# Three attention blocks and a GELU feed-forward block with layer norms

A Trainium2 kernel in raw Bass, and a series of changes to it. Each change is traced through the code, then its result is given.

Raw engine programs run three attention phases (`L0`, `self_attn`, `cross1`) over 8 batches, then `Ffn` over 4 steps of 2 batches, and each engine walks its own loop with first and last steps peeled. In `Ffn`, the sync engine loads `m.f_x` and stores `m.f_xo`, PE transposes and multiplies into `m.ps_scores` and `m.ps_acc`, and Activation applies GELU. Vector splits operands into high and low parts, adds the residual into `m.f_y` and normalises it, while Pool prepares the residual `m.f_r`, computes `m.f_rstd` and applies gamma and beta into `m.f_xo`. All buffers are fixed allocations, so every handoff is ordered by a counting semaphore that compute raises by 1 and a DMA by 16. The wait values are computed from the step index, so each loop must raise a semaphore exactly as often as its readers count.

## The inputs

The reference program's inputs, by name, type and shape:

~~~text
x: float32 [8, 256, 256]
ctx_1024: float32 [8, 256, 256]
mask_BxS_bf1: bool [8, 256]
L0_xattn_Wv: float32 [256, 256]
L0_xattn_bv: float32 [256]
L0_xattn_Wk: float32 [256, 256]
L0_xattn_bk: float32 [256]
L0_xattn_Wq: float32 [256, 256]
L0_xattn_bq: float32 [256]
L0_xattn_Wo: float32 [256, 256]
L0_xattn_bo: float32 [256]
L0_xattn_gamma: float32 [256]
L0_xattn_beta: float32 [256]
L1_xattn_sa_wq: float32 [256, 256]
L1_xattn_sa_wk: float32 [256, 256]
L1_xattn_sa_wv: float32 [256, 256]
L1_xattn_sa_wo: float32 [256, 256]
L1_xattn_ca_wq: float32 [256, 256]
L1_xattn_ca_wk: float32 [256, 256]
L1_xattn_ca_wv: float32 [256, 256]
L1_xattn_ca_wo: float32 [256, 256]
L1_xattn_w1: float32 [256, 1024]
L1_xattn_b1: float32 [1024]
L1_xattn_w2: float32 [1024, 256]
L1_xattn_b2: float32 [256]
L1_xattn_g1: float32 [256]
L1_xattn_be1: float32 [256]
L1_xattn_g2: float32 [256]
L1_xattn_be2: float32 [256]
L1_xattn_g3: float32 [256]
L1_xattn_be3: float32 [256]
~~~

## The kernel

This version passes the check below. Parts that the changes do not touch are left out, as marked.

~~~python
from contextlib import ExitStack
import numpy as np
import concourse.bass as bass
from concourse import mybir
F32 = mybir.dt.float32
F32R = mybir.dt.float32r
BF16 = mybir.dt.bfloat16
U8 = mybir.dt.uint8
ACT = mybir.ActivationFunctionType
ALU = mybir.AluOpType
AX_X = mybir.AxisListType.X
P = 128
B, S, D = 8, 256, 256
H = 16
DH = D // H
FF = 4 * D
T = S // P
KT = D // P
SCALE = float(DH) ** -0.5
Q_PARTS = (0, 0, 0, 1, 1, 2)
K_PARTS = (0, 1, 2, 0, 1, 0)
ROWS = DH * len(Q_PARTS)
MAX_ROW = ROWS
NPART = 3
QUADS = H // 4
CLIP_LO, CLIP_HI = float(np.exp(np.float32(-50.0))), float(np.exp(np.float32(50.0)))
def over_batch(engine, step, loop_from=2):
    for b in range(loop_from):
        step(b, b % 2, b == 0, False)
    with engine.Fori(0, (B - 4) // 2) as pair:
        for j in range(2):
            step(pair * 2 + (loop_from + j), (loop_from + j) % 2, False, False)
    for b in range(loop_from + B - 4, B):
        step(b, b % 2, False, b == B - 1)
def after(engine, sem, value):
    if not isinstance(value, int) or value > 0:
        engine.wait_ge(sem, value)
def reached(engine, seen, sem, value):
    if not isinstance(value, int) or value > 0:
        engine.wait_ge(sem, value)
        engine.sem_inc(seen, 1)
class Chain:
    def __init__(self, engine, sem):
        self.engine, self.sem = engine, sem
    def start(self, done):
        self.done = done
    def link(self, ins):
        self.done = self.done + 1
        ins.then_inc(self.sem, 1)
        self.engine.wait_ge(self.sem, self.done)
class Attention:
    def __init__(self, prev, name, q_src, kv_src, out, w, l0=False, masked=False, eps=1e-5):
        self.name, self.q_src, self.kv_src, self.out, self.w = name, q_src, kv_src, out, w
        self.l0 = l0
        self.masked, self.eps = masked, eps
        self.loads, self.loaded = [], None
        self.own_kv = kv_src is None
        self.prev, self.next = prev, None
        self.jobs = ["x"] + ([] if self.own_kv else ["c"]) + ["q", "k", "v"]
        self.last_T = "x" if self.own_kv else "c"
        self.heads = 1 if l0 else 2
        self.units = H // self.heads
        self.norm_steps = 4 if masked else 2
        self.ahead = 2 if l0 else 1
        if prev is None:
            self.g0 = self.front0 = self.scores0 = self.norm0 = self.c0 = self.clip0 = 0
        else:
            prev.next = self
            self.g0 = prev.g(B)
            self.front0, self.scores0 = prev.front(B), prev.scores(B)
            self.norm0, self.c0, self.clip0 = prev.norm(B), prev.c(B), prev.clip(B)
    def all_loaded(self, engine):
        engine.wait_ge(self.loaded, 16 * len(self.loads))
    def g(self, b):
        return b + self.g0
    def front(self, b):
        return b * len(self.jobs) + self.front0
    def at(self, b, job):
        return self.front(b) + self.jobs.index(job) + 1
    def scores(self, b):
        return b * self.units + self.scores0
    def clip(self, b):
        return b * (0 if self.l0 else self.units) + self.clip0
    def c(self, b):
        return b * (0 if self.own_kv else 1) + self.c0
    def norm(self, b):
        return b * (2 * self.norm_steps) + self.norm0
def attention(nc, m, phases, first_needed, now, ffn):
    L0, self_attn, cross1 = phases
    NTAIL = 4
    NM = T * H // 2
    PACK = 16 * len(Q_PARTS)
    with ExitStack() as ctx:
        def sem(n):
            return ctx.enter_context(nc.semaphore(n))
        x_in, c_in, r_in = sem("x_in"), sem("c_in"), sem("r_in")
        first_in, now_in = sem("first_in"), sem("now_in")
        for group in phases + [ffn]:
            group.loaded = sem("loaded_" + group.name)
        mask_in = sem("mask_in")
        ident_filled, ident_ready = sem("ident_filled"), sem("ident_ready")
        consts_ready, ones_ready, mask_ready = sem("consts_ready"), sem("ones_ready"), sem("mask_ready")
        front_full, front_free = sem("front_full"), sem("front_free")
        tail_full, tail_free = sem("tail_full"), sem("tail_free")
        scores_full, exp_done, clip_done = sem("scores_full"), sem("exp_done"), sem("clip_done")
        max_full, max_done, max_parts = sem("max_full"), sem("max_done"), sem("max_parts")
        maxT_full, maxT_out, max_packed = sem("maxT_full"), sem("maxT_out"), sem("max_packed")
        acc_full, acc_out = sem("acc_full"), sem("acc_out")
        part_h, part_r, part_m, part_l = sem("part_h"), sem("part_r"), sem("part_m"), sem("part_l")
        q_packed, k_packed = sem("q_packed"), sem("k_packed")
        norm_done, resid_ready = sem("norm_done"), sem("resid_ready")
        y_done, var_done, rstd_done = sem("y_done"), sem("var_done"), sem("rstd_done")
        xn_done, xo_done, x_stored = sem("xn_done"), sem("xo_done"), sem("x_stored")
        dve_norm, dve_max, dve_tail, pool_tail = (sem("dve_norm"), sem("dve_max"), sem("dve_tail"),
                                                  sem("pool_tail"))
        stats_seen, load_seen = sem("stats_seen"), sem("load_seen")
        ffn.semaphores(sem)
        block = ctx.enter_context(nc.Block())
        def tok(dram, b):
            return dram[bass.ds(b, 1)].rearrange("a (t p) d -> p (a t) d", p=P)
        def front_target(ph, b, last):
            if last:
                return (ph.next, 0) if ph.next else None
            if ph.l0 and isinstance(b, int) and b + 2 >= B:
                return None
            return ph, b + ph.ahead
        def target_parity(ph, par, last):
            if last:
                return 0
            return par if ph.l0 else 1 - par
        def tail_target(ph, b, first):
            if first:
                return (ph.prev, B - 1) if ph.prev else None
            return ph, b - 1
        @block.sync
        def _(sp):
            def load_inputs(ph, b):
                if ph.prev:
                    after(sp, x_stored, ph.prev.g(b) * 16 + 16)
                    sp.sem_inc(load_seen, 1)
                sp.dma_start(m.xin[:], tok(ph.q_src, b)).then_inc(x_in, 16)
                if not ph.own_kv:
                    sp.dma_start(m.cin[:], tok(ph.kv_src, b)).then_inc(c_in, 16)
            def pack(ph, b, packed, parts, groups, first_part, packed_sem):
                for part, made in enumerate((part_h, part_m, part_l)):
                    reached(sp, load_seen, made, ph.g(b) * 2 + first_part)
                    for g in range(len(groups)):
                        if groups[g] == part:
                            sp.dma_start(packed[g * DH:(g + 1) * DH],
                                         parts[:, part]).then_inc(packed_sem, 16)
            def pack_q_k(ph, b, par):
                pack(ph, b, m.qp[par], m.qs, Q_PARTS, 1, q_packed)
                pack(ph, b, m.kp[par], m.ks, K_PARTS, 2, k_packed)
            def load_residual(ph, b):
                reached(sp, load_seen, y_done, ph.g(b))
                sp.dma_start(m.rin[:], tok(ph.q_src, b)).then_inc(r_in, 16)
            def store_x(ph, b):
                reached(sp, load_seen, xo_done, ph.g(b) + 1)
                sp.dma_start(tok(ph.out, b), m.xo[:]).then_inc(x_stored, 16)
            load_inputs(L0, 0)
            for tile, dram in first_needed:
# ... lines 162 to 164 left out
            sp.dma_start(*m.mask_load).then_inc(mask_in, 16)
            reached(sp, load_seen, front_full, L0.at(0, "c"))
            load_inputs(L0, 1)
            pack_q_k(L0, 0, 0)
            reached(sp, load_seen, front_full, L0.at(1, "c"))
            load_inputs(L0, 2)
            pack_q_k(L0, 1, 1)
            def load_weights(group):
                for tile, dram in group.loads:
                    sp.dma_start(tile, dram).then_inc(group.loaded, 16)
            def step_l0(ph, b, par, first, last):
                front = front_target(ph, b, last)
                if front:
                    reached(sp, load_seen, front_full, front[0].at(front[1], front[0].last_T))
                if last:
                    load_inputs(ph.next, 1)
# ... lines 181 to 197 left out
            def pack_max(b, par):
                sp.dma_start(m.qp[par][MAX_ROW:MAX_ROW + NPART], m.maxT[:]).then_inc(max_packed, 16)
# ... lines 200 to 231 left out
        def _(pe):
            def mm(out, lhsT, rhs, k=0, n=1):
                return nc.tensor.matmul(out, lhsT, rhs, start=(k == 0), stop=(k == n - 1))
            def front_bank(ph, b, job):
                after(pe, front_free, ph.at(b, job) - 1)
            def transposes(ph, b, job):
                src = m.xin if job == "x" else m.cin
                front_bank(ph, b, job)
                pe.wait_ge(*((x_in, ph.g(b) * 16 + 16) if job == "x" else (c_in, ph.c(b) * 16 + 16)))
                for t in range(T):
                    for k in range(KT):
                        last = nc.tensor.transpose(m.ps_front[:, k * S + t * P:k * S + (t + 1) * P],
                                                   src[:, t, k * P:(k + 1) * P], m.ident_f[:])
                last.then_inc(front_full, 1)
            def transpose_inputs(ph, b):
                transposes(ph, b, "x")
                if not ph.own_kv:
                    transposes(ph, b, "c")
            def project_qk(ph, b, job):
                front_bank(ph, b, job)
                srcT = m.xT if job == "q" or ph.own_kv else m.cT
                for mt in range(KT):
                    for k in range(KT):
                        last = mm(m.ps_front[:, mt * S:(mt + 1) * S],
                                  ph.w[job][:, k, mt * P:(mt + 1) * P], srcT[:, k, :], k, KT)
                last.then_inc(front_full, 1)
            def project_v(ph, b):
                front_bank(ph, b, "v")
                srcT = m.xT if ph.own_kv else m.cT
                for t in range(T):
                    for k in range(KT):
                        last = mm(m.ps_front[:, t * D:(t + 1) * D], srcT[:, k, t * P:(t + 1) * P],
                                  ph.w["v"][:, k, :], k, KT)
                last.then_inc(front_full, 1)
# ... lines 266 to 292 left out
            def transpose_max(b):
                pe.wait_ge(max_parts, b + 1)
                out = m.ps_scores[:, 2, 0:P].bitcast(BF16)
                for t in range(T):
                    last = nc.tensor.transpose(out[:, t * P:(t + 1) * P],
                                               m.mparts[:, t].rearrange("p c h -> p (c h)"), m.ident_b[:])
                last.then_inc(maxT_full, 1)
            def attend(ph, b, par, quad):
# ... lines 301 to 304 left out
                if quad == 0:
                    pe.wait_ge(front_free, ph.at(b, "v"))
                after(pe, acc_out, ph.g(b) * QUADS + quad - 1)
                for kt in range(T):
# ... lines 309 to 312 left out
            def tail_bank(ph, b, i):
                after(pe, tail_free, ph.g(b) * NTAIL + i)
            def context_rows(ph, b, half):
                tail_bank(ph, b, half)
                pe.wait_ge(acc_out, ph.g(b) * QUADS + 2 * half + 2)
                for t in range(T):
                    for q2 in range(2):
                        at = (t * 2 + q2) * P
                        last = nc.tensor.transpose(m.ps_tail[:, at:at + P],
                                                   m.acc[:, 2 * half + q2, t * P:(t + 1) * P], m.ident_f[:])
                last.then_inc(tail_full, 1)
            def context_back(ph, b):
                tail_bank(ph, b, 2)
                pe.wait_ge(norm_done, ph.g(b) * 2 + 2)
                for t in range(T):
                    for k in range(KT):
                        last = nc.tensor.transpose(m.ps_tail[:, k * S + t * P:k * S + (t + 1) * P],
                                                   m.ctx[:, t, k * P:(k + 1) * P], m.ident_f[:])
                last.then_inc(tail_full, 1)
            def project_out(ph, b):
                tail_bank(ph, b, 3)
                for t in range(T):
                    for k in range(KT):
                        last = mm(m.ps_tail[:, t * D:(t + 1) * D], m.ctxT[:, k, t * P:(t + 1) * P],
                                  ph.w["o"][:, k, :], k, KT)
                last.then_inc(tail_full, 1)
            pe.wait_ge(ident_ready, 1)
            transpose_inputs(L0, 0)
            pe.wait_ge(first_in, 16 * len(first_needed))
            for b in range(2):
                if b:
                    transpose_inputs(L0, b)
                project_qk(L0, b, "q")
                if b == 0:
                    pe.wait_ge(now_in, 16 * len(now))
                project_qk(L0, b, "k")
                if b == 0:
# ... lines 350 to 356 left out
                def maxima(*units):
                    for u in units if not last else ():
                        max_scores(b + 1, 1 - par, u)
                def heads(*units):
                    for u in units:
                        scores(ph, b, par, u)
# ... lines 363 to 467 left out
        def _(act):
            def evac_T(ph, b, job):
                act.wait_ge(front_full, ph.at(b, job))
                dst = m.xT if job == "x" else m.cT
                nc.scalar.copy(dst[:].rearrange("p k n -> p (k n)"), m.ps_front[:]).then_inc(front_free, 1)
            def high_part(ph, b, job):
                parts, packed = (m.qs, q_packed) if job == "q" else (m.ks, k_packed)
                act.wait_ge(front_full, ph.at(b, job))
                after(act, packed, ph.g(b) * PACK)
                if ph.l0:
# ... lines 478 to 483 left out
            def evac_v(ph, b, par):
                act.wait_ge(front_full, ph.at(b, "v"))
                nc.scalar.copy(m.vaug[par][:, :, :, 0:DH],
                               m.ps_front[:].rearrange("p (t h d) -> p t h d", t=T, h=H)).then_inc(front_free, 1)
            def exp(ph, b, u):
                act.wait_ge(scores_full, ph.scores(b) + u + 1)
                quad, at = u * ph.heads // 4, u * ph.heads % 4
                after(act, acc_full, ph.g(b) * QUADS + quad - 1)
                bank = (u % 2) * ph.heads
                out = m.probs[quad % 2][:, at:at + ph.heads].rearrange("p h t n -> p h (t n)")
                nc.scalar.activation(out, m.ps_scores[:, bank:bank + ph.heads, :], ACT.Exp,
                                     scale=SCALE).then_inc(exp_done, 1)
            def evac_acc(ph, b, quad):
                act.wait_ge(acc_full, ph.g(b) * QUADS + quad + 1)
                after(act, tail_full, ph.g(b) * NTAIL - NTAIL + 1 + quad // 2)
                nc.scalar.copy(m.acc[:, quad, :], m.ps_acc[:, quad % 2, 0:S]).then_inc(acc_out, 1)
            def evac_ctxT(ph, b):
                act.wait_ge(tail_full, ph.g(b) * NTAIL + 3)
                nc.scalar.copy(m.ctxT[:].rearrange("p k n -> p (k n)"), m.ps_tail[:]).then_inc(tail_free, 1)
            def evac_maxT(b):
                act.wait_ge(maxT_full, b + 1)
                after(act, max_packed, b * 16)
                nc.scalar.copy(m.maxT[:], m.ps_scores[:, 2, 0:P].bitcast(BF16)[0:NPART * H, :]
                               ).then_inc(maxT_out, 1)
            def evac_inputs(ph, b):
                evac_T(ph, b, "x")
                if not ph.own_kv:
                    evac_T(ph, b, "c")
            for b in range(2):
                evac_inputs(L0, b)
                if b == 0:
                    act.wait_ge(first_in, 16 * len(first_needed))
                high_part(L0, b, "q")
                if b == 0:
                    act.wait_ge(now_in, 16 * len(now))
                high_part(L0, b, "k")
            evac_maxT(0)
# ... lines 521 to 591 left out
        def _(dve):
# ... lines 593 to 617 left out
            def evac_v(ph, b, par):
                dve.wait_ge(front_full, ph.at(b, "v"))
                nc.vector.tensor_tensor(
                    m.vaug[par][:, :, :, 0:DH], m.ps_front[:].rearrange("p (t h d) -> p t h d", t=T, h=H),
                    ph.w["bv"][:].rearrange("p t (h d) -> p t h d", h=H), ALU.add).then_inc(front_free, 1)
            def row_max(b, u):
                dve.wait_ge(max_full, b * NM + u + 1)
                if u == 0:
                    after(dve, max_parts, b)
                t, h0 = u // (H // 2), 2 * (u % (H // 2))
                nc.vector.reduce_max(m.rmax[:, t, h0:h0 + 2],
                                     m.ps_scores[:, 2 + u % 2, :].rearrange("p (h n) -> p h n", h=2),
                                     AX_X).then_inc(max_done, 1)
# ... lines 631 to 639 left out
            def clip(ph, b, u):
                dve.wait_ge(exp_done, ph.scores(b) + u + 1)
                quad, at = u // 2, 2 * (u % 2)
                p = m.probs[quad % 2][:, at:at + 2].rearrange("p h t n -> p (h t n)")
                nc.vector.tensor_scalar(p, p, CLIP_LO, CLIP_HI, ALU.max, ALU.min).then_inc(clip_done, 1)
            def normalise(ph, b, half):
# ... lines 646 to 666 left out
                nc.vector.tensor_tensor(
                    out, rowsT[:, :, :, 0:DH],
                    rden[:].rearrange("p t (h o) -> p t h o", o=1).to_broadcast((P, T, H // 2, DH)),
                    ALU.mult).then_inc(norm_done, 1)
                dve.wait_ge(norm_done, ph.g(b) * 2 + half + 1)
                dve.sem_inc(tail_free, 1)
            def add_and_stats(ph, b):
# ... lines 674 to 680 left out
                nc.vector.tensor_tensor(m.y[:].rearrange("p t d -> p (t d)"), m.ps_tail[:],
                                        m.rin[:].rearrange("p t d -> p (t d)"), ALU.add).then_inc(y_done, 1)
                dve.wait_ge(y_done, ph.g(b) + 1)
                dve.sem_inc(tail_free, 1)
# ... lines 685 to 690 left out
            def scale_rows(ph, b):
                dve.wait_ge(rstd_done, ph.g(b) + 1)
                after(dve, xo_done, ph.g(b))
                for t in range(T):
                    last = nc.vector.tensor_scalar(m.xn[:, t, :], m.y[:, t, :], m.mv[:, t, 0:1],
                                                   m.rstd[:, t:t + 1], ALU.subtract, ALU.mult)
                last.then_inc(xn_done, 1)
            nc.vector.memset(m.neg_half[:], -0.5)
            for eps, tile in m.eps.items():
# ... lines 700 to 707 left out
            dve.wait_ge(mask_ready, 1)
            dve.wait_ge(first_in, 16 * len(first_needed))
            for b in range(2):
                lower_parts(L0, b, "q")
                if b == 0:
                    dve.wait_ge(now_in, 16 * len(now))
                lower_parts(L0, b, "k")
                if b == 0:
# ... lines 716 to 721 left out
                def maxima(start, end):
                    for u in range(start, end) if not last else ():
                        row_max(b + 1, u)
# ... lines 725 to 773 left out
        def _(pool):
            tail = Chain(pool, pool_tail)
            def low_part(ph, b, job):
                parts, i = (m.qs, 0) if job == "q" else (m.ks, 1)
                pool.wait_ge(part_m, ph.g(b) * 2 + i + 1)
                nc.gpsimd.tensor_tensor(parts[:, 2], m.rest[i][:], parts[:, 1], ALU.subtract).then_inc(part_l, 1)
            def rstd(ph, b):
                tail.start(ph.g(b) * 2)
                pool.wait_ge(var_done, ph.g(b) + 1)
                tail.link(nc.gpsimd.tensor_tensor(m.vare[:], m.mv[:, :, 1], m.eps[ph.eps][:, 0:T], ALU.add))
                nc.gpsimd.tensor_tensor(m.rstd[:], m.vare[:], m.neg_half[:, 0:T], ALU.pow).then_inc(rstd_done, 1)
            def affine(ph, b):
                tail.start(ph.g(b) * 2 + 1)
                pool.wait_ge(xn_done, ph.g(b) + 1)
                tail.link(nc.gpsimd.tensor_tensor(m.xg[:], m.xn[:], ph.w["gamma"][:], ALU.mult))
                after(pool, x_stored, ph.g(b) * 16)
                nc.gpsimd.tensor_tensor(m.xo[:], m.xg[:], ph.w["beta"][:], ALU.add).then_inc(xo_done, 1)
            def residual(ph, b):
                pool.wait_ge(r_in, ph.g(b) * 16 + 16)
                nc.gpsimd.tensor_tensor(m.rin[:], m.rin[:], ph.w["bo"][:], ALU.add).then_inc(resid_ready, 1)
            nc.gpsimd.memset(m.ident_f[:], 0.0)
            nc.gpsimd.memset(m.ident_b[:], 0.0).then_inc(ident_filled, 1)
# ... lines 796 to 809 left out
            def step(ph, b, par, first, last):
                front, old = front_target(ph, b, last), tail_target(ph, b, first)
                if front and front[0].l0:
                    low_part(*front, "q")
                    low_part(*front, "k")
                if old:
                    rstd(*old)
                    affine(*old)
                if ph.l0:
                    residual(ph, b)
                for c, at in enumerate((0, 1, B - 2, B - 1)):
                    if ph is self_attn and isinstance(b, int) and b == at:
                        ffn.split_weights(pool, c)
            for ph in phases:
                ph.all_loaded(pool)
                over_batch(pool, lambda *at: step(ph, *at))
            ffn.weights_split(pool)
            ffn.residual(pool, 0)
            rstd(ph, B - 1)
            affine(ph, B - 1)
            ffn.norm(pool)
class Ffn:
    PAIR = 2
    NT = PAIR * T
    FT = FF // P
    NSTEP = B // PAIR
    PASSES = ((0, 0), (0, 1), (1, 0))
    def __init__(self, nc, m, x_src, out, w):
        self.nc, self.m, self.x_src, self.out, self.w = nc, m, x_src, out, w
        self.name, self.loads, self.loaded = "ffn", [], None
    def all_loaded(self, engine):
        engine.wait_ge(self.loaded, 16 * len(self.loads))
    def semaphores(self, sem):
        self.x_in = sem("ffn_x_in")
        self.w_high, self.w_low = sem("ffn_w_high"), sem("ffn_w_low")
        self.xT_full = sem("ffn_xT_full")
        self.x_high, self.x_low = sem("ffn_x_high"), sem("ffn_x_low")
# ... lines 847 to 849 left out
        self.down_done = sem("ffn_down_done")
        self.y_done = sem("ffn_y_done")
        self.resid_ready = sem("ffn_resid_ready")
        self.stats_done = sem("ffn_stats_done")
        self.var_done = sem("ffn_var_done")
        self.vare_done = sem("ffn_vare_done")
        self.rstd_done = sem("ffn_rstd_done")
        self.xn_done = sem("ffn_xn_done")
        self.xg_done = sem("ffn_xg_done")
        self.xo_done = sem("ffn_xo_done")
        self.stored = sem("ffn_stored")
    def steps(self, engine, step):
        step(0, True, False)
        with engine.Fori(1, self.NSTEP - 1) as i:
            step(i, False, False)
        step(self.NSTEP - 1, False, True)
    def tok(self, dram, i):
        return dram[bass.ds(i * self.PAIR, self.PAIR)].rearrange("a (t p) d -> p (a t) d", p=P)
    def split_weights(self, pool, c):
        nc, m = self.nc, self.m
        raw = m.f_staged[c][:].rearrange("p a n -> p (a n)")
        high, low = ((w[:, part, c % 2].rearrange("p a n -> p (a n)") if c >= 2 else w[:, part, c % 2])
                     for w, part in ((m.f_w[c // 2], 0), (m.f_w[c // 2], 1)))
        self.all_loaded(pool)
        nc.gpsimd.tensor_copy(high, raw).then_inc(self.w_high, 1)
        pool.wait_ge(self.w_high, c + 1)
        nc.gpsimd.tensor_tensor(low, raw, high.bitcast(F32), ALU.subtract).then_inc(self.w_low, 1)
    def weights_split(self, engine):
        engine.wait_ge(self.w_low, 4)
    def load(self, sp, seen, i, x_stored, before):
        if isinstance(i, int) and i == 0:
            reached(sp, seen, self.w_low, 4)
        reached(sp, seen, x_stored, (before + i * self.PAIR + self.PAIR) * 16)
        sp.dma_start(self.m.f_x[:], self.tok(self.x_src, i)).then_inc(self.x_in, 16)
    def load_and_store(self, sp, seen, x_stored, before):
        def store(i):
            reached(sp, seen, self.xo_done, i + 1)
            sp.dma_start(self.tok(self.out, i), self.m.f_xo[:]).then_inc(self.stored, 16)
        def step(i, first, last):
            if not first:
                store(i - 1)
            if not last:
                reached(sp, seen, self.xT_full, i * self.PAIR + self.PAIR)
                reached(sp, seen, self.resid_ready, i + 1)
                self.load(sp, seen, i + 1, x_stored, before)
        self.steps(sp, step)
        store(self.NSTEP - 1)
        reached(sp, seen, self.stored, 16 * self.NSTEP)
    def transposes(self, pe, i):
        nc, m = self.nc, self.m
        pe.wait_ge(self.x_in, i * 16 + 16)
        for a in range(self.PAIR):
            for t in range(T):
                for k in range(KT):
                    last = nc.tensor.transpose(m.ps_scores[:, a, k * S + t * P:k * S + (t + 1) * P],
                                               m.f_x[:, a * T + t, k * P:(k + 1) * P], m.ident_f[:])
            last.then_inc(self.xT_full, 1)
    def up(self, pe, i, f, first):
        m = self.m
        if f == 0:
            pe.wait_ge(self.x_low, i * self.PAIR + self.PAIR)
        if not (first and f < 2):
            pe.wait_ge(self.gelu_done, i * self.FT + f - 1)
        products = [(k, wp, xp) for k in range(KT) for wp, xp in self.PASSES]
        for n, (k, wp, xp) in enumerate(products):
            mm = self.nc.tensor.matmul(m.ps_scores[:, 2 + f % 2, :], m.f_w1[:, wp, k, f * P:(f + 1) * P],
                                       m.f_xT[:, xp, k, :], start=(n == 0), stop=(n == len(products) - 1))
        mm.then_inc(self.up_full, 1)
    def down(self, pe, i, f, first):
        m = self.m
        pe.wait_ge(self.h_low, i * self.FT + f + 1)
        if f == 0 and not first:
            pe.wait_ge(self.y_done, i * self.PAIR)
        for t in range(self.NT):
            for n, (hp, wp) in enumerate(self.PASSES):
                first_of_bank, last_of_bank = (t % T, n) == (0, 0), (t % T, n) == (T - 1, len(self.PASSES) - 1)
                mm = self.nc.tensor.matmul(m.ps_acc[:, t // T, (t % T) * D:(t % T + 1) * D],
                                           m.f_h[:, hp, f % 2, t * P:(t + 1) * P], m.f_w2[:, wp, f // 4, f % 4, :],
                                           start=(f == 0 and first_of_bank), stop=(f == self.FT - 1 and last_of_bank))
        mm.then_inc(self.down_done, 1)
    def products(self, pe):
        def step(i, first, last):
            for f in range(1 if not first else self.FT, self.FT):
                if f == 1:
                    self.up(pe, i, 0, False)
                if f == self.FT - 1 and not last:
                    self.transposes(pe, i + 1)
                self.up(pe, i, f, False)
                self.down(pe, i, f - 1, False)
            if first:
                self.transposes(pe, 1)
            self.down(pe, i, self.FT - 1, first)
        self.steps(pe, step)
    def evac_x(self, act, i):
        nc, m = self.nc, self.m
        for a in range(self.PAIR):
            act.wait_ge(self.xT_full, i * self.PAIR + a + 1)
            if a == 0 and not (isinstance(i, int) and i == 0):
                act.wait_ge(self.up_full, i * self.FT)
            nc.scalar.copy(m.f_xT[:, 0, :, a * S:(a + 1) * S],
                           m.ps_scores[:, a, :].rearrange("p (k n) -> p k n", k=KT)).then_inc(self.x_high, 1)
    def gelu(self, act, i, f, first):
        m = self.m
        act.wait_ge(self.up_full, i * self.FT + f + 1)
        if not (first and f < 2):
            act.wait_ge(self.h_low, i * self.FT + f - 1)
        self.nc.scalar.activation(m.f_g[:, f % 2, :], m.ps_scores[:, 2 + f % 2, :], ACT.Gelu,
                                  bias=self.w["b1"][:, f:f + 1]).then_inc(self.gelu_done, 1)
    def gelus(self, act):
        def step(i, first, last):
            if not first:
                for f in range(self.FT):
                    self.gelu(act, i, f, False)
            if not last:
                self.evac_x(act, i + 1)
        self.steps(act, step)
    def low_x(self, dve, i):
        nc, m = self.nc, self.m
        for a in range(self.PAIR):
            dve.wait_ge(self.x_high, i * self.PAIR + a + 1)
            at = slice(a * S, (a + 1) * S)
            nc.vector.tensor_tensor(m.f_xT[:, 1, :, at], m.ps_scores[:, a, :].rearrange("p (k n) -> p k n", k=KT),
                                    m.f_xT[:, 0, :, at].bitcast(F32), ALU.subtract).then_inc(self.x_low, 1)
    def split_h(self, dve, i, f, first):
        nc, m = self.nc, self.m
        dve.wait_ge(self.gelu_done, i * self.FT + f + 1)
        if not (first and f < 2):
            dve.wait_ge(self.down_done, i * self.FT + f - 1)
        high, low = m.f_h[:, 0, f % 2, :], m.f_h[:, 1, f % 2, :]
        nc.vector.tensor_copy(high, m.f_g[:, f % 2, :]).then_inc(self.h_high, 1)
        dve.wait_ge(self.h_high, i * self.FT + f + 1)
        nc.vector.tensor_tensor(low, m.f_g[:, f % 2, :], high.bitcast(F32), ALU.subtract).then_inc(self.h_low, 1)
    def add_residual(self, dve, i, first):
        nc, m = self.nc, self.m
        dve.wait_ge(self.down_done, i * self.FT + self.FT)
        dve.wait_ge(self.resid_ready, i + 1)
        if not first:
            dve.wait_ge(self.xo_done, i)
        for a in range(self.PAIR):
            nc.vector.tensor_tensor(m.f_y[:, a * T:(a + 1) * T].rearrange("p t d -> p (t d)"), m.ps_acc[:, a, :],
                                    m.f_r[:, a * T:(a + 1) * T].rearrange("p t d -> p (t d)"),
                                    ALU.add).then_inc(self.y_done, 1)
    def stats(self, dve, seen, i):
        nc, m = self.nc, self.m
        dve.wait_ge(self.y_done, i * self.PAIR + self.PAIR)
        for t in range(self.NT):
            last = nc.vector.bn_stats(m.f_stats[:, t, :], m.f_y[:, t, :])
        last.then_inc(self.stats_done, 1)
        dve.wait_ge(self.stats_done, i + 1)
        dve.sem_inc(seen, 1)
        for t in range(self.NT):
            last = nc.vector.bn_aggr(m.f_mv[:, t, :], m.f_stats[:, t, :])
        last.then_inc(self.var_done, 1)
    def scale_rows(self, dve, i):
        nc, m = self.nc, self.m
        dve.wait_ge(self.rstd_done, i + 1)
        for t in range(self.NT):
            xn = nc.vector.tensor_scalar(m.f_y[:, t, :], m.f_y[:, t, :], m.f_mv[:, t, 0:1],
                                         m.f_rstd[:, t:t + 1], ALU.subtract, ALU.mult)
        xn.then_inc(self.xn_done, 1)
    def rows(self, dve, seen):
        def step(i, first, last):
            for f in range(self.FT) if not first else ():
                self.split_h(dve, i, f, False)
                if f == 0:
                    self.stats(dve, seen, i - 1)
                if f == 3:
                    self.scale_rows(dve, i - 1)
            if not last:
                self.low_x(dve, i + 1)
            self.add_residual(dve, i, first)
        self.steps(dve, step)
        self.stats(dve, seen, self.NSTEP - 1)
        self.scale_rows(dve, self.NSTEP - 1)
    def residual(self, pool, i):
        nc, m = self.nc, self.m
        pool.wait_ge(self.x_in, i * 16 + 16)
        for a in range(self.PAIR):
            r = nc.gpsimd.tensor_tensor(m.f_r[:, a * T:(a + 1) * T], m.f_x[:, a * T:(a + 1) * T],
                                        self.w["b2"][:], ALU.add)
        r.then_inc(self.resid_ready, 1)
    def norm(self, pool):
        nc, m, w = self.nc, self.m, self.w
        def step(i, first, last):
            if not last:
                pool.wait_ge(self.y_done, i * self.PAIR + self.PAIR)
                self.residual(pool, i + 1)
            pool.wait_ge(self.var_done, i + 1)
            nc.gpsimd.tensor_tensor(m.f_vare[:], m.f_mv[:, :, 1], m.eps[1e-5][:], ALU.add).then_inc(self.vare_done, 1)
            pool.wait_ge(self.vare_done, i + 1)
            nc.gpsimd.tensor_tensor(m.f_rstd[:], m.f_vare[:], m.neg_half[:], ALU.pow).then_inc(self.rstd_done, 1)
            pool.wait_ge(self.xn_done, i + 1)
            for a in range(self.PAIR):
                y = m.f_y[:, a * T:(a + 1) * T]
                g = nc.gpsimd.tensor_tensor(y, y, w["gamma"][:], ALU.mult)
            g.then_inc(self.xg_done, 1)
            pool.wait_ge(self.xg_done, i + 1)
            if not first:
                pool.wait_ge(self.stored, i * 16)
            for a in range(self.PAIR):
                o = nc.gpsimd.tensor_tensor(m.f_xo[:, a * T:(a + 1) * T], m.f_y[:, a * T:(a + 1) * T],
                                            w["beta"][:], ALU.add)
            o.then_inc(self.xo_done, 1)
        self.steps(pool, step)
class Memory:
    pass
def build(nc, a, out):
    with ExitStack() as ctx:
        def sb(name, shape, dt=F32):
            return ctx.enter_context(nc.sbuf_tensor(name, shape, dt))
        def pair(name, shape, dt):
            return [sb(f"{name}{i}", shape, dt) for i in range(2)]
        m = Memory()
        m.ident_f, m.ident_b = sb("ident_f", [P, P]), sb("ident_b", [P, P], BF16)
        m.mask_u8, m.maskf = sb("mask_u8", [P, B, T], U8), sb("maskf", [P, B, T])
        m.neg_half = sb("neg_half", [P, 2 * T])
        m.eps = {1e-6: sb("eps_l0", [P, 2 * T]), 1e-5: sb("eps_l1", [P, 2 * T])}
        m.xin, m.cin, m.rin = sb("xin", [P, T, D]), sb("cin", [P, T, D]), sb("rin", [P, T, D])
        m.xT, m.cT = sb("xT", [P, KT, S]), sb("cT", [P, KT, S])
        m.qs, m.ks = sb("q_parts", [P, NPART, KT, S], BF16), sb("k_parts", [P, NPART, KT, S], BF16)
        m.rest = pair("rest", [P, KT, S], F32)
        m.vaug = pair("v_ones", [P, T, H, 32], F32)
        m.probs = pair("probs", [P, 4, T, S], F32)
        m.acc = sb("acc", [P, QUADS, S])
        m.rmax, m.rrest = sb("rmax", [P, T, H]), sb("rmax_rest", [P, T, H])
        m.mparts, m.maxT = sb("max_parts", [P, T, P // H, H], BF16), sb("maxT", [NPART * H, S], BF16)
        m.den, m.den2, m.rden, m.rden2 = (sb(n, [P, T, H // 2]) for n in ("den", "den2", "rden", "rden2"))
        m.ctx, m.ctxT = sb("ctx", [P, T, D]), sb("ctxT", [P, KT, S])
        m.y, m.xn, m.xg, m.xo = (sb(n, [P, T, D]) for n in ("y", "xn", "xg", "xo"))
        m.stats, m.mv = sb("stats", [P, T, 6]), sb("mv", [P, T, 2])
        m.vare, m.rstd = sb("vare", [P, T]), sb("rstd", [P, T])
        m.f_x, m.f_r, m.f_y, m.f_xo = (sb(f"f_{n}", [P, 2 * T, D]) for n in ("x", "r", "y", "xo"))
        m.f_staged = m.f_x, m.f_r, m.f_y, m.f_xo
        m.f_w1 = sb("f_w1", [P, 2, KT, FF], F32R)
        m.f_w2 = sb("f_w2", [P, 2, 2, FF // P // 2, D], F32R)
# ... lines 1085 to 1087 left out
        m.ps_scores = ctx.enter_context(nc.psum_tensor("ps_scores", [P, 4, 512], F32))
        m.ps_acc = ctx.enter_context(nc.psum_tensor("ps_acc", [P, 2, 512], F32))
        m.ps_front = ctx.enter_context(nc.psum_tensor("ps_front", [P, 512], F32))
        m.ps_tail = ctx.enter_context(nc.psum_tensor("ps_tail", [P, 512], F32))
        x1 = nc.dram_tensor("x_after_l0", (B, S, D), F32, kind="Internal").ap()
        x2 = nc.dram_tensor("x_after_self", (B, S, D), F32, kind="Internal").ap()
        x3 = nc.dram_tensor("x_after_cross", (B, S, D), F32, kind="Internal").ap()
        def mat(name, dram):
            n = dram.shape[1]
            t = sb(name, [P, dram.shape[0] // P, n])
            return t, (t[:], dram.rearrange("(k p) n -> p k n", p=P))
        def cols(name, vec):
            t = sb(name, [P, vec.shape[0] // P])
            return t, (t[:], vec.rearrange("(m p) -> p m", p=P))
        def row(name, vec):
            t = sb(name, [P, T, D])
            src = vec.rearrange("(o t d) -> o t d", o=1, t=1).to_broadcast((P, T, D))
            return t, (t[:], src)
        def weights(prefix, names, kind_cols=(), kind_rows=()):
            w, loads = {}, []
# ... lines 1108 to 1113 left out
            for key, name in kind_rows:
                w[key], load = row(f"{prefix}_{key}", a[name])
                loads.append(load)
            return w, loads
        w0, l0q = weights("l0", [("q", "L0_xattn_Wq")], [("bq", "L0_xattn_bq")])
        w0k, l0 = weights("l0", [("k", "L0_xattn_Wk"), ("v", "L0_xattn_Wv")], [("bk", "L0_xattn_bk")],
                          [("bv", "L0_xattn_bv")])
        w0o, l0o = weights("l0", [("o", "L0_xattn_Wo")], (),
                           [("bo", "L0_xattn_bo"), ("gamma", "L0_xattn_gamma"), ("beta", "L0_xattn_beta")])
        w0.update(w0k)
        w0.update(w0o)
        ws, ls = weights("sa", [(k, f"L1_xattn_sa_w{k}") for k in "qkvo"], (),
                         [("gamma", "L1_xattn_g1"), ("beta", "L1_xattn_be1")])
        wc, lc = weights("ca", [(k, f"L1_xattn_ca_w{k}") for k in "qkvo"], (),
                         [("gamma", "L1_xattn_g2"), ("beta", "L1_xattn_be2")])
        wf, lf = weights("ff", (), [("b1", "L1_xattn_b1")],
                         [("b2", "L1_xattn_b2"), ("gamma", "L1_xattn_g3"), ("beta", "L1_xattn_be3")])
        with ExitStack() as packed:
            m.qp, m.kp = ([packed.enter_context(nc.sbuf_tensor(f"{n}_packed{i}", [P, H, S], BF16))
# ... lines 1133 to 1144 left out
        ctx_in = a["ctx_1024"]
        cross0 = Attention(None, "l0", a["x"], ctx_in, x1, w0, l0=True, eps=1e-6)
        self_attn = Attention(cross0, "sa", x1, None, x2, ws, masked=True)
        cross1 = Attention(self_attn, "ca", x2, ctx_in, x3, wc)
# ... lines 1149 to 1152 left out
_INS = ["x", "ctx_1024", "mask_BxS_bf1",
# ... lines 1154 to 1159 left out
_BY_HEAD_PAIR = ("L0_xattn_Wq", "L0_xattn_bq", "L0_xattn_Wk", "L0_xattn_bk",
                 "L1_xattn_sa_wq", "L1_xattn_sa_wk", "L1_xattn_ca_wq", "L1_xattn_ca_wk")
def kernel(**inputs):
# ... lines 1163 to 1168 left out
    for name in _INS:
# ... lines 1170 to 1177 left out
        args[name] = nc.dram_tensor(f"in_{name}", v.shape, _mybir.dt.from_np(v.dtype), kind="ExternalInput").ap()
    out = nc.dram_tensor("out_0", (B, S, D), F32, kind="ExternalOutput").ap()
# ... lines 1180 to 1183 left out
~~~

## The check

Each version is built for the chip and then run in the instruction-level simulator with its race detector on. The run must end, and the outputs must be finite and agree with the reference within bounds. A version can fail by a data race (a PSUM bank conflict among them), a semaphore race, a deadlock, NaN or inf, wrong values, a read of memory that it has not written, or a refusal by the build. The simulator fills memory that was never written with NaN and refuses most reads of bytes that still belong to an earlier tile.

## Change 1, to the kernel above

~~~diff
--- before.py
+++ after.py
@@ -886,15 +886,19 @@
             reached(sp, seen, self.xo_done, i + 1)
             sp.dma_start(self.tok(self.out, i), self.m.f_xo[:]).then_inc(self.stored, 16)
         def step(i, first, last):
-            if not first:
-                store(i - 1)
             if not last:
                 reached(sp, seen, self.xT_full, i * self.PAIR + self.PAIR)
                 reached(sp, seen, self.resid_ready, i + 1)
                 self.load(sp, seen, i + 1, x_stored, before)
+            if not first:
+                store(i - 1)
         self.steps(sp, step)
-        store(self.NSTEP - 1)
-        reached(sp, seen, self.stored, 16 * self.NSTEP)
+        for a in range(self.PAIR):
+            i = self.NSTEP - 1
+            reached(sp, seen, self.xo_done, i + a + 1)
+            sp.dma_start(self.tok(self.out, i)[:, a * T:(a + 1) * T],
+                         self.m.f_xo[:, a * T:(a + 1) * T]).then_inc(self.stored, 16)
+        reached(sp, seen, self.stored, 16 * (self.NSTEP - 1 + self.PAIR))
     def transposes(self, pe, i):
         nc, m = self.nc, self.m
         pe.wait_ge(self.x_in, i * 16 + 16)
@@ -1021,6 +1025,14 @@
         self.steps(dve, step)
         self.stats(dve, seen, self.NSTEP - 1)
         self.scale_rows(dve, self.NSTEP - 1)
+        nc, m, w = self.nc, self.m, self.w
+        dve.wait_ge(self.xn_done, self.NSTEP)
+        dve.wait_ge(self.stored, 16 * (self.NSTEP - 1))
+        for a in range(self.PAIR):
+            at = slice(a * T, (a + 1) * T)
+            nc.vector.tensor_tensor(m.f_y[:, at], m.f_y[:, at], w["gamma"][:], ALU.mult).then_inc(self.xg_done, 1)
+            dve.wait_ge(self.xg_done, self.NSTEP + a)
+            nc.vector.tensor_tensor(m.f_xo[:, at], m.f_y[:, at], w["beta"][:], ALU.add).then_inc(self.xo_done, 1)
     def residual(self, pool, i):
         nc, m = self.nc, self.m
         pool.wait_ge(self.x_in, i * 16 + 16)
@@ -1038,6 +1050,8 @@
             nc.gpsimd.tensor_tensor(m.f_vare[:], m.f_mv[:, :, 1], m.eps[1e-5][:], ALU.add).then_inc(self.vare_done, 1)
             pool.wait_ge(self.vare_done, i + 1)
             nc.gpsimd.tensor_tensor(m.f_rstd[:], m.f_vare[:], m.neg_half[:], ALU.pow).then_inc(self.rstd_done, 1)
+            if last:
+                return
             pool.wait_ge(self.xn_done, i + 1)
             for a in range(self.PAIR):
                 y = m.f_y[:, a * T:(a + 1) * T]
~~~

The change issues each FFN load ahead of the previous step's store, moves the last step's gamma and beta work from Pool to Vector, and stores that step in two halves. Two things are to be checked: whether the counts of `xg_done`, `xo_done` and `stored` match every wait across both engines, and whether `load` placed before `store(i - 1)` leaves no circular wait with `norm`.

Pool's `step` now returns for `i = 3`, so its steps 0 to 2 leave `xg_done` and `xo_done` at 3. Vector raises each once per half, to 4 and 5. Those are the values of `dve.wait_ge(self.xg_done, self.NSTEP + a)` and `reached(sp, seen, self.xo_done, i + a + 1)`. `stored` receives 3 × 16 from whole stores and 2 × 16 from halves, the 80 of the final wait. Vector's wait for 48 comes before either half is released, so it proves that three whole reads of `m.f_xo` ended. Pool's last use of `m.f_y` is in step 2, and `add_residual` at step 3 waits for `xo_done` at 3. The counts match.

In sync step i, `load` stands behind waits for `xT_full` at 2i + 2, whose transposes read the load issued before it, and for `resid_ready` at i + 1, raised by `residual(i)`. `residual(0)` runs before `norm`; for i of 1 or more that call sits in `norm` step i - 1 ahead of its `stored` wait. The `norm` step before it needs only 16(i - 2), covered by stores issued in earlier sync steps. `store(i - 1)` needs `norm` step i - 1, which needs at most `store(i - 2)`, also issued earlier. Each of these waits points backwards, so no circle forms.

Verdict: it passes the check.

Result: the version passed the check.

## Change 2, on top of change 1

~~~diff
--- before.py
+++ after.py
@@ -886,6 +886,8 @@
             reached(sp, seen, self.xo_done, i + 1)
             sp.dma_start(self.tok(self.out, i), self.m.f_xo[:]).then_inc(self.stored, 16)
         def step(i, first, last):
+            if not first:
+                store(i - 1)
             if not last:
                 reached(sp, seen, self.xT_full, i * self.PAIR + self.PAIR)
                 reached(sp, seen, self.resid_ready, i + 1)
~~~

The change adds a `store(i - 1)` ahead of the load in the sync engine's FFN `step`, while the one after the load stays. Two things are to be checked: whether each wait on `stored` in `norm` and `rows` still proves that every issued read of `m.f_xo` has finished, and whether the final `stored` wait in `load_and_store` covers every store to `self.out`.

The sync steps 1, 2 and 3 each issue `store(i - 1)` twice, raising `stored` by 32 per step. `norm` still waits for 16 · i. At i = 2 it asks for 32, which the two copies of `store(0)` supply without `store(1)`. Vector's wait for 48 can be met before `store(2)` is issued. These waits no longer prove that reads of `m.f_xo` ended. The total is 6 × 16 + 2 × 16 = 128, so the final wait for 80 does not cover every store.

An earlier clash exists at i = 1. Both copies of `store(0)` write `self.tok(self.out, 0)`. Between them stand waits on `xT_full`, `resid_ready`, `x_stored` and `xo_done`, and none on `stored`. The DMA page of the Trainium skill says that two DMAs on one queue are not ordered and only the full completion count shows landed data. So the second write to `out` races the first. Pool's overwrite of `m.f_xo` in step 1 stands behind `residual(2)`, which needs the load issued between the copies. Alone, this overlap writes equal bytes on a chip; the loose counts give no such assurance.

Verdict: it fails with a data race.

Result: the version failed with a data race.

~~~text
RaceCondition: Single-core race (core 0)
WRITE(out_0) without proper synchronization with prior op WRITE(out_0) that updates ffn_stored to 16, but this WRITE only waited on ffn_stored >= 0. Both are SDMA packets (numbered per (queue, engine) ring, over the whole run, in the order their producers registered them): prior is packets on HWDGE queue of SP (qSPDynamicHW) engines 0,1,2,3,4,5,6,7,8,9,10,11,12,13,14,15 (#417 on engine 0); current is packets on HWDGE queue of SP (qSPDynamicHW) engines 0,1,2,3,4,5,6,7,8,9,10,11,12,13,14,15 (#419 on engine 0): same ring (engine 0), but no packet from #417 up to (not including) #419 carries DMB o [cut]
[cut]
~~~

## Change 3, to the kernel above

~~~diff
--- before.py
+++ after.py
@@ -886,15 +886,19 @@
             reached(sp, seen, self.xo_done, i + 1)
             sp.dma_start(self.tok(self.out, i), self.m.f_xo[:]).then_inc(self.stored, 16)
         def step(i, first, last):
-            if not first:
-                store(i - 1)
             if not last:
                 reached(sp, seen, self.xT_full, i * self.PAIR + self.PAIR)
                 reached(sp, seen, self.resid_ready, i + 1)
                 self.load(sp, seen, i + 1, x_stored, before)
+            if not first:
+                store(i - 1)
         self.steps(sp, step)
-        store(self.NSTEP - 1)
-        reached(sp, seen, self.stored, 16 * self.NSTEP)
+        for a in range(self.PAIR):
+            i = self.NSTEP - 1
+            reached(sp, seen, self.xo_done, i + a + 1)
+            sp.dma_start(self.tok(self.out, i)[:, a * T:(a + 1) * T],
+                         self.m.f_xo[:, a * T:(a + 1) * T]).then_inc(self.stored, 16)
+        reached(sp, seen, self.stored, 16 * (self.NSTEP - 1 + self.PAIR))
     def transposes(self, pe, i):
         nc, m = self.nc, self.m
         pe.wait_ge(self.x_in, i * 16 + 16)
~~~

The change issues each FFN load ahead of the previous step's store and splits the last store into two half transfers, each with its own wait on `xo_done`. Two things are to be checked: whether `load` placed before `store(i - 1)` leaves no circular wait with `norm`, and whether the increments of `xo_done` in `norm` reach the count that each half's wait names.

In sync step i, `load` stands behind waits for `xT_full` at 2i + 2, whose transposes read the previously issued load, and for `resid_ready` at i + 1. For i of 1 or more, `residual(i)` raises the latter in `norm` step i - 1, ahead of that step's `stored` wait. The `norm` step before that asks `stored` for only 16(i - 2), which stores from earlier sync steps supply. `store(i - 1)` waits for `norm` step i - 1, which needs at most `store(i - 2)`, issued one sync step earlier. The new order closes no circle.

`norm` runs four steps, and each executes `o.then_inc(self.xo_done, 1)` once, outside its loop over `a`. The count therefore ends at 4. The split store uses i = 3 and waits for `i + a + 1`: 4 for the first half and 5 for the second. The first half goes out after Pool's step 3. For the second, Pool has no increment left, because `ffn.norm(pool)` closes its queue. The sync engine waits for a fifth increment that nobody makes; `stored` stops at 64 of 80, and the run never ends.

Verdict: it deadlocks.

Result: the version deadlocked.

~~~text
DeadlockException: Deadlock detected!
simulate(): machine quiescent with 5 timeline(s) still parked — deadlock:
  The program has branches, so an instruction said to be still to come may never run.
  Core 0: SP is stuck at I-1064 (EventSemaphore, just before kernel.py:899): ffn_xo_done (Sem169) is 4 and must be >= 5. Everything found on this core that adds to it has run; PL I-8984 (TensorTensor, kernel.py:1054) is the last in program order.
  Core 0: PE is stuck at I-8993 (EventSemaphore, just after kernel.py:930): barrier_Pool_Activation_PE_DVE_SP_release (Sem97) is 0 and must be >= 1. PL I-9000 (EventSemaphore) would add 4, but comes 1 instruction after I-8999, where PL is stuck.
[cut]
~~~
